# A change to a kernel

A Trainium2 kernel in Tile. Each change is traced through the code before it is run; then its result is given, and at the end why.

## The inputs

From the reference program:

~~~python
kernel_name = 'mk_macaron_d2_jaxref_r8_d865b0'
~~~

The reference program's inputs, by name, type and shape:

~~~text
L0_attn_x: float32 [8, 256, 128]
L0_attn_Wq: float32 [128, 128]
L0_attn_Wk: float32 [128, 128]
L0_attn_Wv: float32 [128, 128]
L0_attn_Wo: float32 [128, 128]
L0_attn_Wbeta: float32 [16, 128]
L0_attn_rms_weight: float32 [128]
L0_ffn_gate_w: float32 [8, 128]
L0_ffn_gate_b: float32 [8]
L0_ffn_w1: float32 [8, 128, 512]
L0_ffn_b1: float32 [8, 512]
L0_ffn_w2: float32 [8, 512, 128]
L0_ffn_b2: float32 [8, 128]
L1_attn_w_qkv: float32 [128, 384]
L1_attn_w_out: float32 [128, 128]
L1_attn_b_out: float32 [128]
L1_attn_gamma: float32 [128]
L1_attn_beta: float32 [128]
L1_ffn_Wg: float32 [128, 8]
L1_ffn_W1: float32 [8, 128, 256]
L1_ffn_W2: float32 [8, 256, 128]
~~~

## The kernel

This version passes the check below. Parts that the changes do not touch are left out, as marked.

~~~python
from contextlib import ExitStack
import concourse.bass as bass
import concourse.tile as tile
from concourse.ap import dram_disjoint_views
from concourse import mybir
from concourse.masks import make_identity
from concourse._compat import with_exitstack
F32 = mybir.dt.float32
I32 = mybir.dt.int32
BF16 = mybir.dt.bfloat16
AF = mybir.ActivationFunctionType
ALU = mybir.AluOpType
AX = mybir.AxisListType
PSUM = bass.MemoryType.PSUM
DRAM = bass.MemoryType.DRAM
P = 128
B, S, D = 8, 256, 128
NH, HD = 16, 8
E = 8
SL = P // B
NT = S // SL
TB = 4
NB = NT // TB
BW = TB * P
CT = TB * SL
F0, F1 = 512, 256
CHUNKS = [(0, 3), (3, 4), (7, 4), (11, 3), (14, 2)]
BANKS = {"h": 3, "y": 2, "m": 2, "f": 1, "gates": 1}
CAP = B * S // E
SORTED = {"f0": 9, "f1": 8}
EPS = 1e-5
QSCALE = 1.0 / HD**0.5
LAGS = {"pe": 0.5, "act": 0.3, "dve": 0.2, "pool": 0.2, "sp": 2.5}
class Weave:
    def __init__(self, load, breathe):
        self.table, self.load = None, load
        self.breathe, self.run_of_rows = breathe, 0
        self.free = dict.fromkeys(("pe", "act", "dve", "pool", "sp"), 0.0)
        self.done = {}
        self.now = 0.0
        self.streams, self.at, self.nexts, self.ranks, self.rank = [], [], [], [], 0
    def also(self, engine, us, lag=0.2):
        self.free[engine] = max(self.now, self.free[engine]) + us
        return self.free[engine] + lag
    def mark(self, key, us=None):
        self.done[key] = self.now if us is None else us
    def spawn(self, stream, rank=None):
        self.ranks.append(self.rank if rank is None else rank)
        self.streams.append(stream)
        self.at.append(self.now)
        self.nexts.append(next(stream, None))
    def run(self, streams):
        for rank, s in streams:
            self.spawn(s, rank)
        streams, at, nexts = self.streams, self.at, self.nexts
        while any(n is not None for n in nexts):
            best = None
            for i, n in enumerate(nexts):
                if n is None:
                    continue
                if n[0] in self.free:
# ... lines 62 to 66 left out
                else:
                    continue
                if best is None or (start, -self.ranks[i], at[i]) < best[:3]:
                    best = start, -self.ranks[i], at[i], i
            if best is None:
                raise RuntimeError([(st.__name__, n) for st, n in zip(streams, nexts) if n])
            start, _, _, i = best
            self.rank = self.ranks[i]
            if nexts[i][0] in self.free:
                engine, us, lag, table = nexts[i] + (None, None, LAGS[nexts[i][0]], None)[len(nexts[i]) :]
                if engine == "pool":
                    if start > self.free["pool"] + 1.0:
# ... lines 79 to 95 left out
def kernel_body(ctx: ExitStack, tc: tile.TileContext, a: dict, out: bass.AP):
    nc = tc.nc
    act, dve, pe, pool = nc.scalar, nc.vector, nc.tensor, nc.gpsimd
    const = ctx.enter_context(tc.tile_pool(name="const", bufs=1))
    work = ctx.enter_context(tc.tile_pool(name="work", bufs=2))
    small = ctx.enter_context(tc.tile_pool(name="small", bufs=3))
    psum = {}
    x = const.tile([P, NT, D], F32, name="x")
    first = CHUNKS[0][1]
    nc.sync.dma_start(out=x[:, :first, :], in_=a["x"][:, :first, :])
    def load(name, cols, queue=nc.sync):
        t = const.tile([P, cols], F32, name=f"w_{name}")
        queue.dma_start(out=t, in_=a[name])
        return t
# ... lines 110 to 112 left out
    ident = const.tile([P, P], F32, name="ident")
    make_identity(nc, ident)
    ones = const.tile([P, P], F32, name="ones")
    pool.memset(ones, 1.0)
    mean_col = const.tile([P, 1], F32, name="mean_col")
    pool.memset(mean_col, 1.0 / D)
    minus_half = const.tile([P, 1], F32, name="minus_half")
    pool.memset(minus_half, -0.5)
    rev = const.tile([P, E], F32, name="rev")
    for e in range(E):
        pool.memset(rev[:, e : e + 1], float(E - e))
    earlier = const.tile([P, P], F32, name="earlier")
# ... lines 125 to 128 left out
    row = const.tile([P, 4], I32, name="row")
    pool.iota(row, pattern=[[0, 4]], base=0, channel_multiplier=1)
    col = const.tile([P, 4], I32, name="col")
    pool.iota(col, pattern=[[1, 4]], base=0, channel_multiplier=0)
    part = const.tile([P, 4], F32, name="part")
    x1 = const.tile([P, NT, D], F32, name="x1")
    pool.memset(x1[:, : (NT + E) // 2, :], 0.0)
    rows0 = load("rows0", 5 * D + NH + 1, act)
    wqT, wkT, wvT, woT, b2 = (rows0[:, i * D : (i + 1) * D] for i in range(5))
    b2 = b2[:E, :]
    wbT, rms_w = rows0[:, 5 * D : 5 * D + NH], rows0[:, 5 * D + NH :]
    rows1 = const.tile([P, 7 * D + E], F32, name="w_rows1")
    wq1, wk1, wv1, w_out, b_out, gamma, beta = (rows1[:, i * D : (i + 1) * D] for i in range(7))
    Wg = rows1[:, 7 * D :]
    def slots_of(n, k=2):
        return (k * n * P + E * (P - 1)) // P
    def bank(tag, k, shape, name):
        return psum["pool"].tile(shape, F32, tag=f"{tag}{k % BANKS[tag]}", name=name, bufs=1)
    def bc(t, n):
        return t.unsqueeze(len(t.shape)).to_broadcast([*t.shape, n])
    def bc_mid(t, n):
        return t.unsqueeze(1).to_broadcast([t.shape[0], n, t.shape[1]])
    def woven(dram, moe, pools):
        scan_room = pools.enter_context(ExitStack())
        scan = scan_room.enter_context(tc.tile_pool(name="scan", bufs=2))
        def breathe():
            pool.tensor_tensor(breath, breath, minus_half.to_broadcast([P, 2]), ALU.pow)
# ... lines 156 to 158 left out
        xd = dram.tile([B, S, D], F32, name="xd", tag="xd", bufs=1)
        n_f = F0 // P
        n_c = len(CHUNKS)
        def vec(n):
            return "dve", 0.07 + 0.00105 * n, 0.14
        tile_no = const.tile([P, slots_of(NT)], F32, name="tile_no")
# ... lines 165 to 168 left out
        before = const.tile([E, 2, E], F32, name="before")
        pool.memset(before, 1.0)
        pool.affine_select(
            out=before[:, 1, :], in_=before[:, 1, :], compare_op=ALU.is_ge, fill=0.0, base=0,
            pattern=[[1, E]], channel_multiplier=-1,
        )
        ones16, earlier16 = (const.tile([P, P], BF16, name=name) for name in ("ones16", "earlier16"))
        before16 = const.tile([E, 2, E], BF16, name="before16")
        breath = const.tile([P, 2], F32, name="breath")
        def constants():
# ... lines 179 to 181 left out
            yield vec(E)
            dve.tensor_copy(before16[:, 1, :], before[:, 1, :])
            yield vec(P)
            dve.tensor_copy(ones16, ones)
# ... lines 186 to 198 left out
        heads_of = const.tile([P, NH], F32, name="heads_of")
# ... lines 200 to 205 left out
        tiny = const.tile([P, 1], F32, name="tiny")
        pool.memset(tiny, 1e-30)
        sooner = const.tile([P, E, E], I32, name="sooner")
# ... lines 209 to 213 left out
        order = const.tile([P, 2], F32, name="order")
        for k in range(2):
            pool.memset(order[:, k : k + 1], float(k))
        centred = const.tile([P, 2, E], F32, name="centred")
# ... lines 218 to 222 left out
        is_sorted = set(calls) - {("in", 0), ("out", n_c - 1)}
        unsorted = [key for key in calls if key not in is_sorted]
        chosen = {}
        sizes = {key: n for key, (_, n) in calls.items()}
        sizes.update(SORTED)
        sorted_tiles = {key: slots_of(sizes[key]) for key in calls if key in is_sorted}
        places = {key: i % 2 for i, key in enumerate(sorted_tiles)}
        rooms = list(sorted_tiles.values())[:2]
        for i in range(2):
            sorted_tiles[f"f{i}"] = slots_of(SORTED[f"f{i}"], 1)
            places[f"f{i}"] = 2 + i
            rooms.append(sorted_tiles[f"f{i}"])
        SQRT, SILU, EXP, GELU = (f"{f}_and_others" for f in ("sqrt", "silu", "exp", "gelu"))
        def inverse_root(v, eps, n, name, tag, bufs):
            ve = small.tile([P, n], F32, name=f"ve{name}", tag=f"rstd{tag}", bufs=bufs)
            yield vec(n)
            dve.tensor_scalar(ve, v, eps, None, ALU.add)
            yield "pool", 0.4 + 0.17 * n
            rs = small.tile([P, n], F32, name=f"rs{name}", tag=f"rs{tag}", bufs=bufs)
            pool.tensor_tensor(rs, ve, minus_half.to_broadcast([P, n]), ALU.pow)
            return rs
        def statistics(src, n, name, tag, bufs=1):
            mv = small.tile([P, n, 2], F32, name=f"mv{name}", tag=f"mv{n}{tag}", bufs=bufs)
            for i in range(n):
                st = small.tile([P, 6], F32, name=f"st{name}_{i}", tag="st", bufs=4)
                yield vec(D)
                dve.bn_stats(st, src[:, i, :])
                yield vec(8)
                dve.bn_aggr(mv[:, i, :], st)
            rs = yield from inverse_root(mv[:, :, 1], EPS, n, name, f"{n}{tag}", bufs)
            off = small.tile([P, n], F32, name=f"off{name}", tag=f"off{n}{tag}", bufs=bufs)
            yield vec(n)
            dve.scalar_tensor_tensor(off, mv[:, :, 0], -1.0, rs, ALU.mult, ALU.mult)
            return rs, off
        def layer_norm(dst, src, n, name, tag, bufs=1):
            rs, off = yield from statistics(src, n, name, tag, bufs)
            yield from normalized(dst, src, n, rs, off)
        def normalized(dst, src, n, rs, off):
            for i in range(n):
                yield "act", 0.28, 0.05
                act.activation(
                    dst[:, i, :], src[:, i, :], AF.Identity, bias=off[:, i : i + 1],
                    scale=rs[:, i : i + 1],
                )
        most = max(*SORTED.values(), *(n for _, n in calls.values()))
        def flat(shape, n, name, tag, dt, bufs, nt=None):
            size = 1
            for m in shape[1:]:
                size *= m
            top = TB if n <= TB else most
            room = size // nt * slots_of(top) if nt and size % nt == 0 else size // n * top
            t = moe.tile([P, room], dt, name=name, tag=f"{tag}{top}", bufs=bufs if top == TB else 1)[:, :size]
            return t if len(shape) == 2 else t.rearrange("p (a b) -> p a b", b=shape[2])
# ... lines 276 to 309 left out
        def centring(i, w):
            b = yield from acquire("m")
            yield "pe", 0.2
            pg = bank("m", b, [P, E], f"pgm{i}")
            pe.matmul(pg, lhsT=ones, rhs=w, start=True, stop=True)
            yield vec(E)
            dve.scalar_tensor_tensor(centred[:, i], pg, -1.0 / D, w, ALU.mult, ALU.add)
            mark(("free", "m", b))
            mark(("centred", i))
        def logits(xT, w, m, name):
            b = yield from acquire("m")
            yield "pe", 0.2 * m
            pl = bank("m", b, [P, TB, E], f"pl{name}")
            for i in range(m):
                pe.matmul(pl[:, i, :], lhsT=xT[:, i * P : (i + 1) * P], rhs=w, start=True, stop=True)
            return b, pl
        def transposed(src, m, name, tag):
            b = yield from acquire("m")
            yield "pe", 0.15 * m
            pt = bank("m", b, [P, TB, P], f"pt{name}")
            for i in range(m):
                pe.transpose(pt[:, i, :], src[:, i, :], ident)
            yield "act", 0.1 + 0.13 * m
            xT = work.tile([P, BW], F32, name=f"xT{name}", tag=tag)[:, : m * P]
            act.copy(xT, pt[:, :m].rearrange("p a b -> p (a b)"))
            mark(("free", "m", b))
            return xT
        def gates(key):
# ... lines 338 to 341 left out
            def own(shape, tag, dt=F32):
                return flat(shape, n, f"{tag}{name}", tag, dt, 1)
            def kept(shape, tag):
                return flat(shape, n, f"{tag}{name}", f"{tag}k", F32, 2)
# ... lines 346 to 348 left out
                def norms():
                    rs, off = yield from statistics(xs, n, name, "g")
                    c["rs"] = rs
                    mark(("statistics", key))
                    yield from normalized(xn, xs, n, rs, off)
                    mark(("normalized", key))
# ... lines 355 to 363 left out
                    dve.tensor_tensor(lg[:, g : g + m, :], pl[:, :m], bc(c["rs"][:, g : g + m], E), ALU.mult)
# ... lines 365 to 376 left out
            for g in range(0, n, TB):
                m = min(TB, n - g)
                big = [
                    moe.tile([P, TB, E, E], F32, name=f"big{name}_{g}_{k}", tag=f"big{k}", bufs=1)[:, :m]
# ... lines 381 to 421 left out
        def turned_gates(key, g, m):
# ... lines 423 to 432 left out
            gT = work.tile([E, BW], F32, name=f"gT{name}_{g}", tag="gT", bufs=1)
# ... lines 434 to 450 left out
        def route(key, then=None, meanwhile=None):
            c = chosen[key]
            n = sizes[key]
            K = c["o"].shape[1]
# ... lines 455 to 457 left out
            def own(shape, tag, dt=F32):
                return flat(shape, n, f"{tag}{name}", tag, dt, 1, nt)
            def kept(shape, tag, dt=I32):
                return flat(shape, n, f"{tag}{name}", f"{tag}k", dt, 2, nt)
# ... lines 462 to 475 left out
            over = moe.tile([E, most], F32, name=f"over{name}", tag="over", bufs=1)[:, :n]
# ... lines 477 to 480 left out
            tiles = moe.tile([E, 1], F32, name=f"tiles{name}", tag="tiles", bufs=1)
            yield vec(n)
            dve.tensor_reduce(tiles, over, AX.X, ALU.add)
            tb = moe.tile([E, P], BF16, name=f"tb{name}", tag="tb", bufs=1)
# ... lines 485 to 492 left out
            sel = moe.tile([P, 2, most, E], F32, name=f"sel{name}", tag="sel", bufs=1)[:, :K, :n, :]
# ... lines 494 to 534 left out
        def dram_rows(i, nt):
            rows = [
                nc.dram_tensor(f"rows_{i}_{k}", [nt * P, D], F32, kind="Internal").ap() for k in range(2)
            ]
            return rows
        def clearing():
            for k, ((rows, _), us) in enumerate(zip(buffers, (15.0, 45.0, 300.0, 340.0))):
                yield "until", us
                n = rows.shape[0] // P
                for r in range(0, n, (NT + E) // 2):
                    m = min(n - r, (NT + E) // 2)
                    yield "sp", 0.4, 2.0
                    sync.dma_start(
                        out=rows[r * P : (r + m) * P].rearrange("(p w) d -> p w d", p=P), in_=x1[:, :m, :]
                    )
                mark(("clear", k))
        buffers = [dram_rows(i, nt) for i, nt in enumerate(rooms)]
        dram_of = {key: buffers[i] for key, i in places.items()}
        WB = 8
        W2 = moe.tile([P, E, F0], F32, name="W2", tag="W2", bufs=1)
# ... lines 555 to 558 left out
        def experts_of(key, t, engine):
            m = min(TB, sorted_tiles[key] - t)
            _, values = nc.values_load_multi_w_load_instructions(
                chosen[key]["te"][0:1, t : t + m], engines=[engine], min_val=0, max_val=E - 1,
                skip_runtime_bounds_check_because="the kernel clamps it",
            )
            return values
        def loading():
            for key in [*calls, *("f0", "f1")]:
# ... lines 568 to 570 left out
                for t in range(sorted_tiles[key] if sort else E):
                    k = len(loaded)
                    if key in calls or t % 2 == 0:
# ... lines 574 to 576 left out
                        room = moe.tile([P, F0 + n_f], F32, name=f"w{k}", tag="w", bufs=WB)
# ... lines 578 to 599 left out
        def take():
            yield "weights", taken[0]
            taken[0] += 1
            return loaded[taken[0] - 1]
        def release():
            mark(("released", released[0]))
            released[0] += 1
        def first(w, f):
            return w[:, f * P : (f + 1) * P]
        def second(e, f):
            if isinstance(e, int):
                return W2[:, e, f * D : (f + 1) * D]
            return W2[:, bass.ds(e, 1), f * D : (f + 1) * D].rearrange("p e d -> p (e d)")
        def second1(e, f):
            cols = slice(F1 + f * D, F1 + (f + 1) * D)
            if isinstance(e, int):
                return l1["W"][:, e, cols]
            return l1["W"][:, bass.ds(e, 1), cols].rearrange("p e d -> p (e d)")
        def bias(w, f):
            return w[:, F0 + f : F0 + f + 1]
        banks = dict.fromkeys(BANKS, 0)
        def claim(tag):
            banks[tag] += 1
            return banks[tag] - 1
        def acquire(tag):
            k = claim(tag)
            if k >= BANKS[tag]:
                yield "free", tag, k - BANKS[tag]
            return k
        def hidden(name):
            return work.tile([P, BW], F32, name=name, tag="h", bufs=2 * F0 // P)
        def emptying(k, us, f, table=None):
            yield "act", us, 0.3, table
            f()
            mark(("free", "h", k))
# ... lines 635 to 661 left out
                        def relu(h=h, ph=ph, w=w, f=f):
                            act.activation(h[:, : n * P], ph[:, : n * P], AF.Relu, bias=bias(w, f))
# ... lines 664 to 692 left out
        XB = 3
        def fetching():
            k = 0
            for key, nt in sorted_tiles.items():
                yield "routed", key
                for t in range(0, nt, TB):
# ... lines 699 to 702 left out
                    xs = moe.tile([P, TB, D], F32, name=f"xs{k}", tag="xs", bufs=XB)
# ... lines 704 to 710 left out
        def experts(key):
# ... lines 712 to 717 left out
            def turn(g):
                if g * TB < nt:
# ... lines 720 to 728 left out
                    xT = moe.tile([P, TB, P], F32, name=f"xT{name}_{g}", tag="xsT", bufs=2)
                    weave.spawn(emptying(k, 0.6, lambda: act.copy(xT[:, :m], pt[:, :m])))
                    turned[g] = xT, k
            def store(k, y, py, t, m):
                yield "act", 0.6
                act.copy(y[:, :m], py[:, :m])
                mark(("free", "y", k))
                yield "sp", 0.4, 3.5
                t0 = t - m + 1
                sync.dma_start(
                    out=ys[t0 * P : (t + 1) * P].rearrange("(q p) d -> p q d", p=P), in_=y[:, :m]
                )
                if t == nt - 1:
                    mark(("computed", key))
            sums = {}
            of = second if key in calls else second1
            def second_of(t, e, h, k):
# ... lines 746 to 756 left out
                if t % TB == TB - 1 or t == nt - 1:
                    m = t % TB + 1
                    y = moe.tile([P, TB, D], F32, name=f"y{name}_{t}", tag="y")
# ... lines 760 to 775 left out
                def relu(h=h, ph=ph, w=w):
                    for f in range(n_f):
                        act.activation(h[:, f, :], ph[:, f, :], AF.Relu, bias=bias(w, f))
                def gelu(h=h, ph=ph):
                    act.activation(h, ph, AF.Gelu)
# ... lines 781 to 789 left out
        YG = 10
        BY_VECTOR = ("in", 1), ("out", n_c - 3), ("out", n_c - 2)
        def combining(key, parts):
# ... lines 793 to 797 left out
            def joined(what, g, m):
# ... lines 799 to 823 left out
                for i in range(m):
                    gates = moe.tile([P, 2, P], F32, name=f"dg{name}_{g}_{i}", tag="dg")
# ... lines 826 to 845 left out
            def back():
                for part in parts:
                    yield from joined(*part)
            weave.spawn(back())
            for j in range(2 * n):
# ... lines 851 to 853 left out
                y = moe.tile([P, D], F32, name=f"yg{name}_{j}", tag="yg", bufs=YG)
# ... lines 855 to 862 left out
        MB = 6
        SOON = 0, 1
        def preparing():
            for c in range(n_c):
                yield "x", ("in", c)
                yield from prepare(c)
        def prepare(c):
# ... lines 870 to 872 left out
            xn = work.tile([P, TB, D], F32, name=f"xn{name}", tag="xn0", bufs=1)
# ... lines 874 to 889 left out
            xT = scan.tile([P, BW], F32, name=f"xT{name}", tag="xTs", bufs=1)
# ... lines 891 to 893 left out
            def by_batch(t):
                return t.rearrange("p b (c s) -> p c b s", s=SL)
            def relayout(i, pp, m, f, free, t):
# ... lines 897 to 901 left out
                sp = scan.tile([m, BW], F32, name=f"sp{name}_{i}", tag=f"sp{i % 2 if i < 3 else i}", bufs=1)
# ... lines 903 to 913 left out
                dt = dram.tile([B, m, ct], F32, name=f"dt{name}_{i}", tag=f"dt{i}_{ct}")
# ... lines 915 to 924 left out
            def project(i, wT, m, f, t):
                k = yield from acquire("h")
                yield "pe", 0.22 * n, 0.05
                pp = bank("h", k, [m, BW], f"pp{name}_{i}")
                pe.matmul(pp[:, :w], lhsT=wT, rhs=xT[:, :w], start=True, stop=True)
                weave.spawn(relayout(i, pp, m, f, ("free", "h", k), t))
            norms_of = {}
            def norm(i, sp):
# ... lines 933 to 935 left out
                sq = scan.tile([P, BW], F32, name=f"sq{name}_{i}", tag="sq", bufs=1)
# ... lines 937 to 948 left out
                dn = dram.tile([B, NH, ct], F32, name=f"dn{name}_{i}", tag=f"dn{i}_{ct}")
# ... lines 950 to 952 left out
                t = small.tile([P, CT], F32, name=f"nr{name}_{i}", tag="nr")[:, :ct]
# ... lines 954 to 956 left out
            def root_of(i, t):
                sq = scan.tile([P, BW], F32, name=f"sq{name}_{i}", tag="sq", bufs=1)
# ... lines 959 to 965 left out
                ss = small.tile([P, CT], F32, name=f"ss{name}_{i}", tag="ss")[:, :ct]
# ... lines 967 to 969 left out
                nr = small.tile([P, CT], F32, name=f"nr{name}_{i}", tag="nr")[:, :ct]
                act.activation(nr, ss, AF.Sqrt, bias=tiny)
                norms_of[i] = nr
            def inverse(i, t):
# ... lines 974 to 979 left out
                ne = small.tile([P, CT], F32, name=f"ne{name}_{i}", tag="ne")[:, :ct]
                yield vec(ct)
                dve.tensor_scalar(ne, nr, 1e-6, None, ALU.add)
                ri = small.tile([P, CT], F32, name=f"ri{name}_{i}", tag="ri")[:, :ct]
# ... lines 984 to 988 left out
            k, v, q = (scan.tile([P, HD, CT], F32, name=f"t{name}_{i}", tag=f"t{i}", bufs=1)[:, :, :ct] for i in range(3))
            bt = scan.tile([P, CT], F32, name=f"bt{name}", tag="bt")[:, :ct]
# ... lines 991 to 1004 left out
            kn = scan.tile([P, CT, HD + 1], F32, name=f"kn{name}", tag="kn")[:, :ct]
# ... lines 1006 to 1009 left out
            kb = scan.tile([P, CT, HD], F32, name=f"kb{name}", tag="kb")[:, :ct]
            half = small.tile([P, CT], F32, name=f"half{name}", tag="half", bufs=2)[:, :ct]
# ... lines 1012 to 1015 left out
            prepared[c] = kn, kb, v
            if not c:
                weave.spawn(making_room(c, v))
            mark(("prepared", c))
            weave.spawn(queries(c, q, inverse))
        def making_room(c, v):
# ... lines 1022 to 1024 left out
            for i in range(n):
# ... lines 1026 to 1028 left out
                M = scan.tile([P, SL, HD, HD + 1], F32, name=f"M{name}_{i}", tag="M", bufs=MB)
# ... lines 1030 to 1033 left out
        def queries(c, q, inverse):
            n = CHUNKS[c][1]
            inv = yield from inverse(2, q)
            qn = scan.tile([P, CT, HD], F32, name=f"qns{c}", tag="qn")[:, : n * SL]
            yield "pool", 0.2 + 0.3 * n
            pool.tensor_tensor(qn, q.rearrange("p h t -> p t h"), bc(inv, HD), ALU.mult)
            prepared[c, "q"] = qn
            mark(("queries", c))
        def scanning():
            last = None
            for c in range(n_c):
                yield "room", CHUNKS[c][0]
                yield "prepared", c
                last = yield from steps(c, last)
        def steps(c, last):
# ... lines 1049 to 1051 left out
            end = small.tile([P, HD, HD], F32, name=f"end{c}", tag="end", bufs=2)
            def M(t):
                return states[t0 + t // SL][:, t % SL] if t < ct else end
# ... lines 1055 to 1059 left out
            def e_of(t, mk):
                e = small.tile([P, HD], F32, name=f"e{c}_{t}", tag="e")
                dve.tensor_reduce(e, mk, AX.X, ALU.add)
                return e
            def mk_of(t, name):
                mk = small.tile([P, HD, HD + 1], F32, name=f"mk{c}_{name}", tag="mk")
                dve.tensor_tensor(mk, M(t), bc_mid(kn[:, t + 1], HD), ALU.mult)
                return mk
            m0 = small.tile([P, HD, HD], F32, name=f"m0{c}", tag="u")
# ... lines 1069 to 1071 left out
            r = small.tile([P, HD], F32, name=f"r{c}_0", tag="r")
            dve.tensor_tensor(r, m0k, v[:, :, 0], ALU.subtract)
            for t in range(ct):
# ... lines 1075 to 1077 left out
                if more:
                    yield "dve", 0.09, 0.0
                    rk = small.tile([P, HD], F32, name=f"rk{c}_{t}", tag="rk")
                    dot = small.tile([P, 1], F32, name=f"dot{c}_{t}", tag="dot")
# ... lines 1082 to 1085 left out
                u = small.tile([P, HD, HD], F32, name=f"u{c}_{t}", tag="u")
# ... lines 1087 to 1092 left out
                if more:
                    yield "dve", 0.1, 0.05
                    r = small.tile([P, HD], F32, name=f"r{c}_{t + 1}", tag="r")
# ... lines 1096 to 1102 left out
        def finishing():
            for c in range(n_c):
                yield from finish(c)
        def finish(c):
# ... lines 1107 to 1109 left out
            o = scan.tile([P, BW], F32, name=f"o{name}", tag="o", bufs=1)
            o = o[:, : n * P].rearrange("p (d t) -> p d t", d=HD)
            yield "queries", c
            for i in range(n):
# ... lines 1114 to 1116 left out
                M = states.pop(t0 + i)
                ts = slice(i * SL, (i + 1) * SL)
                qm = scan.tile([P, SL, HD, HD], F32, name=f"qm{name}_{i}", tag="qm")
# ... lines 1120 to 1129 left out
            do = dram.tile([P, HD, ct], F32, name=f"do{name}", tag=f"do{ct}")
            sync.dma_start(out=do, in_=o)
            yield "sp", 0.4, 4.2
            ot = scan.tile([P, BW], F32, name=f"ot{name}", tag="ot", bufs=1)
# ... lines 1134 to 1136 left out
            oT = scan.tile([P, TB, B, SL], F32, name=f"oT{name}", tag="oT", bufs=1)
            act.copy(oT[:, :n], ot.rearrange("p b (c s) -> p c b s", s=SL))
            yield "act", 0.2 + 0.13 * n
            o2 = scan.tile([P, TB, B, SL], F32, name=f"o2{name}", tag="o2", bufs=1)
# ... lines 1141 to 1143 left out
            for i in range(n):
# ... lines 1145 to 1147 left out
                )
            ri = yield from inverse_root(pr[:, :n], 1e-6, n, name, f"{n}o", 1)
            yield "pe", 0.23 * n
            pw = bank("f", 0, [P, TB, D], f"pw{name}")
# ... lines 1152 to 1161 left out
        def routing():
            for key in calls:
                if key == ("in", 1):
                    weave.spawn(centring(0, gwT))
                if key == ("in", 1):
                    yield ("constants",)
                if key[0] == "out":
                    yield "finished", key[1]
                    if key[1] > 1:
                        yield "x", ("out", key[1] - 2)
                yield from gates(key)
        def tensor():
            for key in calls:
                yield from experts(key) if key in is_sorted else dense(key)
        def adds():
            for key in calls:
                if key not in is_sorted:
                    yield from adding(key)
        def combines():
            for key in calls:
                if key == ("in", 2):
                    yield from combining(
                        key, [(("in", c), t - t0, n) for c, (t, n) in enumerate(CHUNKS) if c > 1]
                    )
                elif key in is_sorted:
                    yield from combining(key, [(key, 0, calls[key][1])])
        likely = {}
        def like(c, p0):
# ... lines 1190 to 1193 left out
            def own(shape, tag):
                if tag == "p":
                    return p0[:, t0 : t0 + n]
                if last:
                    return one(shape, f"{tag}{name}")
                return one([P, NT, *shape[2:]], f"{tag}{name}", f"c{tag}")[:, :n]
            mv = small.tile([P, TB, 2], F32, name=f"mv{name}", tag="mv4h")[:, :n]
            for i in range(n):
                st = small.tile([P, 6], F32, name=f"st{name}_{i}", tag="st", bufs=4)
                yield vec(D)
                dve.bn_stats(st, xs[:, i, :])
                yield vec(8)
                dve.bn_aggr(mv[:, i, :], st)
            xT = yield from transposed(xs, n, name, "xTTrue")
            b, pl = yield from logits(xT, centred[:, 1], n, name)
            rs = yield from inverse_root(mv[:, :, 1], EPS, n, name, f"{n}h", 3)
            lg = own([P, n, E], "gate")
            yield vec(n * E)
            dve.tensor_tensor(lg, pl[:, :n], bc(rs, E), ALU.mult)
            mark(("free", "m", b))
            yield from softmax(lg, n, own)
            mark(("liked", c))
        def liking():
# ... lines 1217 to 1220 left out
            pd = dram.tile([B, S, E], F32, name="pd", tag="pd", bufs=1)
# ... lines 1222 to 1235 left out
        def moving():
# ... lines 1237 to 1239 left out
            for c, (t0, n) in enumerate(CHUNKS):
# ... lines 1241 to 1248 left out
                for half in range(2):
                    if not t0 < (half + 1) * NT // 2 <= t0 + n:
                        continue
                    yield "sp", 0.4, 2.5
                    sync.dma_start(
                        out=x1.rearrange("p (b q) d -> p q b d", q=2)[:, half],
                        in_=xd[:, half * P : (half + 1) * P, :].rearrange("b s d -> s b d"),
                    )
                    mark(("x1", half), weave.now + 2.5)
        l1 = {}
        def opening():
            yield "finished", n_c - 1
            scan_room.close()
            l1["room"] = pools.enter_context(tc.tile_pool(name="layer1", bufs=2))
# ... lines 1263 to 1275 left out
        def one(shape, name, tag=None, bufs=1, dt=F32):
            return l1["room"].tile(shape, dt, name=name, tag=tag or name, bufs=bufs)
        GROUPS = {
            "f0": [[2 * b + q for b in range(*bs)] for q, bs in ((0, (0, 4)), (0, (4, B)), (1, (0, 3)), (1, (3, 6)), (1, (6, B)))],
            "f1": [list(range(i, i + TB)) for i in range(0, NT, TB)],
        }
        FEW = {"f0": (1, 3, 4), "f1": (2, 3)}
        ALL = {"f0": (0, 2), "f1": (0, 1)}
        def few_of(key):
            return range(NT - SORTED[key], NT)
        def tiles_of(t, g):
            return t[:, g[0] : g[-1] + 1 : g[1] - g[0]]
        def heads(key):
            yield "room", "layer1"
            c = chosen[key] = dict(xT={})
            if key == "f1":
                c["lg"] = one([P, NT, E], f"lg{key}", "lg")
            c["xn"] = moe.tile([P, most * D], F32, name=f"xn{key}", tag=f"xn{most}", bufs=1)[
                :, : SORTED[key] * D
            ].rearrange("p (n d) -> p n d", d=D)
            for k, g in enumerate(GROUPS[key]):
                weave.spawn(head(key, k, g))
            if key == "f1":
                for k in range(len(GROUPS[key])):
                    yield "head", key, k
            yield from choosing(key)
        def head(key, k, g):
            c = chosen[key]
            if key == "f0":
                yield "x1", GROUPS[key][k][0] % 2
            else:
                yield "attended", g[0] // 2
                yield "attended", g[-1] // 2
            size = len(g)
            dense_too = k in ALL[key]
            src = tiles_of(x1, g)
            name = f"{key}{k}"
            if dense_too:
                xn = moe.tile([P, TB * D], F32, name=f"xn{name}", tag=f"xn{TB}", bufs=1)[:, : size * D]
                xn = xn.rearrange("p (n d) -> p n d", d=D)
                m = ALL[key].index(k)
                yield "through", (unsorted[-2:] if key == "f0" else [("f0", 0), ("f0", 2)])[m]
                yield from head_norm(xn, src, c, k, name)
                xT = c["xT"][k] = yield from transposed(xn, size, name, "xTFalse")
                if key == "f1":
                    b, pl = yield from logits(xT, Wg, size, name)
                    yield vec(size * E)
                    dve.tensor_copy(tiles_of(c["lg"], g), pl[:, :size])
                    mark(("free", "m", b))
            elif key == "f0":
                rows = tiles_of(c["xn"], [t - NT + SORTED[key] for t in g])
                weave.spawn(head_norm(rows, src, c, k, name))
            else:
                rows = tiles_of(c["xn"], [t - NT + SORTED[key] for t in g])
                weave.spawn(head_norm(rows, src, c, k, name))
                yield "centred", 1
                xT = yield from transposed(src, size, name, "xTTrue")
                b, pl = yield from logits(xT, centred[:, 1], size, name)
                yield "rs", name
                yield vec(size * E)
                dve.tensor_tensor(tiles_of(c["lg"], g), pl[:, :size], bc(c["rs", k], E), ALU.mult)
                mark(("free", "m", b))
            mark(("head", key, k))
        def head_norm(xn, src, c, k, name):
            m = src.shape[1]
            mv = small.tile([P, TB, 2], F32, name=f"mv{name}", tag="mv4h")[:, :m]
            for i in range(m):
                st = small.tile([P, 6], F32, name=f"st{name}_{i}", tag="st", bufs=4)
                yield vec(D)
                dve.bn_stats(st, src[:, i, :])
                yield vec(8)
                dve.bn_aggr(mv[:, i, :], st)
            rs = c["rs", k] = yield from inverse_root(mv[:, :, 1], EPS, m, name, f"{m}h", 3)
            mark(("rs", name))
            for i in range(m):
                yield vec(D)
                dve.tensor_scalar(
                    xn[:, i, :], src[:, i, :], mv[:, i, 0:1], rs[:, i : i + 1], ALU.subtract, ALU.mult
                )
            mark(("xn", name))
        def choosing(key):
            c = chosen[key]
            after = dict(took="ex", sc="sd", fe="barred", fr="ex")
            def own(shape, tag, dt=F32):
                return one(shape, f"{tag}{key}", f"c{after.get(tag, tag)}", dt=dt)
            yield ("masks",)
            if key == "f0":
                yield "likely", 0
                p = likely["p"]
# ... lines 1365 to 1367 left out
            thr = small.tile([P, E], F32, name=f"thr{key}", tag="thr")
# ... lines 1369 to 1371 left out
            def many(t, k):
                return t.unsqueeze(2).to_broadcast([P, k, half, E])
            for rnd in range(10):
                cand = small.tile([P, 7, E], F32, name=f"cand{key}_{rnd}", tag="cand")
# ... lines 1376 to 1383 left out
                def sums(h, pc=pc, ge=ge, rnd=rnd):
                    yield "pe", 0.3, 0.25
                    for t in range(h * half, (h + 1) * half):
                        pe.matmul(pc, lhsT=all_ones, rhs=ge[:, :, t], start=t == 0, stop=t == NT - 1)
                    mark(("counted", key, rnd, h))
# ... lines 1389 to 1398 left out
                ok = small.tile([P, 8, E], F32, name=f"ok{key}_{rnd}", tag="ok")
# ... lines 1400 to 1405 left out
                thr = small.tile([P, E], F32, name=f"thr{key}_{rnd}", tag="thr")
                yield vec(8 * E)
                dve.tensor_reduce(thr, ok.rearrange("p k e -> p e k"), AX.X, ALU.max)
            if key == "f0":
                yield "likely", 1
                p = likely["p1"]
# ... lines 1412 to 1443 left out
            yield from first_largest(sc, NT, own([P, NT], "fm"), oh, own)
            o = oh[:, NT - SORTED[key] :, :]
            c.update(both=o, o=o.unsqueeze(1))
            for k in FEW[key]:
                yield "xn", f"{key}{k}"
            mark(("normalized", key))
            def gating():
                gate = own([P, NT, E], "gate")
                yield vec(P)
                dve.scalar_tensor_tensor(gate, oh, 0.5, p, ALU.mult, ALU.mult)
                c["gate"] = gate
                mark(("gate", key))
                mine = own([P, SORTED[key]], "mine")
                yield vec(SORTED[key] * E)
                dve.tensor_reduce(mine, gate[:, NT - SORTED[key] :], AX.X, ALU.add)
                c["mine"] = mine
                mark(("mine", key))
            yield from route(key, meanwhile=gating())
        def everyone(key):
            n_f = F1 // P
            before = None
            yield ("through", unsorted[-1]) if key == "f0" else ("weights of", 4 * B - 1)
            c = chosen[key]
            order = [(k, e) for k in ALL[key] for e in range(E)]
            for n, (k, e) in enumerate(order + [(None, None)]):
                hs = []
                m = len(GROUPS[key][k]) if k is not None else 0
                if e == 0:
                    yield "head", key, k
                if before:
                    yb = yield from acquire("y")
                    py = bank("y", yb, [P, TB, D], f"py{key}_{n}")
                for f in range(n_f):
                    if k is not None:
                        hb = yield from acquire("h")
                        yield "pe", 0.1 + 0.22 * m, 0.2
# ... lines 1480 to 1485 left out
                        def gelu(h=h, ph=ph):
                            act.activation(h, ph, AF.Gelu)
                        weave.spawn(emptying(hb, 0.2 + 0.1 * m, gelu, GELU))
                        hs.append((h, hb))
                    if before:
                        mb = len(GROUPS[key][before[2]])
                        for i in range(f * mb // n_f, (f + 1) * mb // n_f):
                            for b in before[1]:
                                yield "free", "h", b
                            yield "pe", 0.5, 0.2
                            for ff in range(n_f):
                                pe.matmul(
                                    py[:, i, :], lhsT=before[0][ff][:, i * P : (i + 1) * P],
                                    rhs=second1(before[3], ff), start=ff == 0, stop=ff == n_f - 1,
                                )
                if before:
                    weave.spawn(settling(key, py, yb, before[2], before[3], n), 3 if ("gate", key) in weave.done else None)
                if e == E - 1:
                    mark(("through", (key, k)))
                before = [h for h, _ in hs], [b for _, b in hs], k, e
        SHARED = 12
        added = {}
        kept = dict.fromkeys(("f0", "f1"), 0)
        def settling(key, py, yb, k, e, n):
            c = chosen[key]
            m = len(GROUPS[key][k])
            src = py
            waits = ("gate", key) not in weave.done
            if waits:
                i = kept[key]
                kept[key] += 1
                if key == "f1" and i >= E:
                    yield "weighed", 4 * B - 1
                yield "act", 0.2 + 0.1 * m, 0.15
# ... lines 1520 to 1525 left out
            yield "gate", key
            for i, t in enumerate(GROUPS[key][k]):
                yield "dve", 0.28, 0.0
                dve.scalar_tensor_tensor(
                    x1[:, t, :], src[:, i, :], c["gate"][:, t, e : e + 1], x1[:, t, :], ALU.mult, ALU.add
                )
            if not waits:
                mark(("free", "y", yb))
            added[key, k] = added.get((key, k), 0) + 1
            if added[key, k] == E:
                for t in GROUPS[key][k]:
                    mark(("moved", key, t))
        def returning(key):
# ... lines 1539 to 1543 left out
            def back():
                for j, t in enumerate(tiles):
                    yield "got", key, j
                    yield "dve", 0.35, 0.0
                    dve.scalar_tensor_tensor(
                        x1[:, t, :], got.pop(j), c["mine"][:, j : j + 1], x1[:, t, :], ALU.mult, ALU.add
                    )
                    mark(("moved", key, t))
            weave.spawn(back())
            for j in range(len(tiles)):
                yield "pool", 1.27, 0, "rows" if key == "f0" else None
                y = moe.tile([P, D], F32, name=f"yg{key}_{j}", tag="yg", bufs=YG)
                pool.indirect_dma_start(
# ... lines 1557 to 1561 left out
        def storing():
            for b in range(B):
                yield "moved", "f1", 2 * b
                yield "moved", "f1", 2 * b + 1
                yield "sp", 0.4
                sync.dma_start(
                    out=out[b].rearrange("(q s) d -> s q d", s=P), in_=x1[:, 2 * b : 2 * b + 2, :]
                )
        H1 = HD + 1
        SCORE_BANKS = ["h", "m", "h", "f", "h", "m"]
        s_no = [0]
        made, vs, relued = {}, [], {}
        def s_bank(shape, name):
            return (yield from s_banks([(shape, name)]))[0]
        def s_banks(wanted):
            got = []
            for _ in wanted:
                tag = SCORE_BANKS[s_no[0] % len(SCORE_BANKS)]
                s_no[0] += 1
                got.append((tag, claim(tag)))
            for tag, k in got:
                if k >= BANKS[tag]:
                    yield "free", tag, k - BANKS[tag]
            return [
                (bank(tag, k, shape, name), ("free", tag, k)) for (tag, k), (shape, name) in zip(got, wanted)
            ]
        def projecting():
# ... lines 1589 to 1597 left out
            for b in range(B):
                for t in (2 * b, 2 * b + 1):
                    yield "moved", "f0", t
                if b > 1:
                    yield "weighed", 4 * b - 5
# ... lines 1603 to 1605 left out
        def project(b):
            xn = one([P, 2, D], f"xna{b}", "xna", 2)
            yield from layer_norm(xn, x1[:, 2 * b : 2 * b + 2], 2, f"a{b}", "a")
            pt, free = yield from s_bank([P, 2, P], f"pta{b}")
            yield "pe", 0.35, 0.2
# ... lines 1611 to 1619 left out
            if b == B - 1:
                xs = x1[:, 2 * b : 2 * b + 2, :]
                yield "pool", 0.75
                pool.tensor_tensor(xs, xs, bc_mid(beta, 2), ALU.add)
# ... lines 1624 to 1652 left out
        def scoring():
            for n in range(4 * B):
# ... lines 1655 to 1657 left out
                if n == 0:
                    for t in GROUPS["f0"][ALL["f0"][1]]:
                        yield "moved", "f0", t
                if n == 4:
                    yield "all of", "f0"
                if n > 2:
                    yield "weighed", n - 3
# ... lines 1665 to 1679 left out
        def relu_of(n, g, ps, free, w, left):
            if g % 2:
                yield "act", 0.55, 0.1
                act.activation(w, ps, AF.Relu)
            else:
                yield "dve", 0.65, 0.1
                dve.tensor_scalar(w, ps, 0.0, None, ALU.max)
            mark(free, weave.now - 0.6)
            left[0] -= 1
            if not left[0]:
                mark(("weights of", n))
        def weighing():
# ... lines 1692 to 1716 left out
        def summing(b, j, pa, yb, sums):
            yield "act", 0.58, 0.15
            act.copy(sums[:, j - 1 : j + 1, :], pa)
            mark(("free", "y", yb))
            if j == 3:
                weave.spawn(attended(b, sums), 3)
        def attended(b, sums):
            xb = made[b][3]
            on = one([P, 2, NH, HD], f"on{b}", "on", 2)
            for qc in range(2):
# ... lines 1727 to 1734 left out
                den = small.tile([P, 4, 4], F32, name=f"den{b}_{qc}", tag="den")
                yield vec(16)
                dve.tensor_scalar(den, pq[:, :, :, HD], 1e-6, None, ALU.add)
                rd = small.tile([P, 4, 4], F32, name=f"rd{b}_{qc}", tag="rd")
# ... lines 1739 to 1763 left out
            if b == B - 1:
                mv = small.tile([P, 2, 2], F32, name=f"mvy{b}", tag="mvl")
                for i in range(2):
                    st = small.tile([P, 6], F32, name=f"sty{b}_{i}", tag="st", bufs=4)
# ... lines 1768 to 1802 left out
    with tc.tile_pool(name="psum", bufs=2, space=PSUM) as psum["pool"], tc.tile_pool(
        name="dram", bufs=2, space=DRAM
    ) as dram, tc.tile_pool(name="moe", bufs=2) as moe, ExitStack() as pools, tc.manual_schedule(
# ... lines 1806 to 1822 left out
    def wide(v):
        return np.broadcast_to(v, (P, v.shape[-1]))
# ... lines 1825 to 1845 left out
def kernel(**inputs):
# ... lines 1847 to 1850 left out
    for name, v in _layout(inputs).items():
        arrays[f"in_{name}_dram"] = v
        args[name] = nc.dram_tensor(
            f"in_{name}_dram", v.shape, mybir.dt.from_np(v.dtype), kind="ExternalInput"
        ).ap()
    out = nc.dram_tensor("out_0_dram", (B, S, D), F32, kind="ExternalOutput").ap()
# ... lines 1857 to 1861 left out
~~~

## The check

Each version is built for the chip and then run in the instruction-level simulator with its race detector on. The run must end, and the outputs must be finite and agree with the reference within bounds. A version can fail by a data race, a semaphore race, a deadlock, NaN or inf, wrong values, a read of memory that it has not written, or a refusal by the build. The simulator fills memory that was never written with NaN and refuses most reads of bytes that still belong to an earlier tile. Tile gives a tile its slot at its first write; tiles of one tag take their slots in the order in which the code first writes them, while other ready work may be reordered; a deadlock over slots is found when the kernel is built. The race detector takes semaphore waits and drains, with what follows from them, as order. Queue order serves between TensorE's matmuls and transposes, except in the row-tile case below; on another engine it does not order a compute instruction's write after an earlier compute instruction's read, whatever the distance. It also counts as data races, when nothing orders them, two engines on one PSUM bank and 32-partition quadrant, reads included; two matmuls from different row tiles of one tiling mode into one bank and quadrant; and two Pool instructions in which different Q7 cores both read or both write the same 16 partitions, the cores being counted from each operand's start partition. A wait on an engine's compute instruction covers its earlier compute instructions. Most reads of SBUF or PSUM bytes last written under another tensor's name are refused, padding included.

## Change 1, to the kernel above

~~~diff
--- before.py
+++ after.py
@@ -27,7 +27,7 @@
 CHUNKS = [(0, 3), (3, 4), (7, 4), (11, 3), (14, 2)]
 BANKS = {"h": 3, "y": 2, "m": 2, "f": 1, "gates": 1}
 CAP = B * S // E
-SORTED = {"f0": 9, "f1": 8}
+SORTED = {"f0": 10, "f1": 8}
 EPS = 1e-5
 QSCALE = 1.0 / HD**0.5
 LAGS = {"pe": 0.5, "act": 0.3, "dve": 0.2, "pool": 0.2, "sp": 2.5}
@@ -1197,7 +1197,7 @@
                 if last:
                     return one(shape, f"{tag}{name}")
                 return one([P, NT, *shape[2:]], f"{tag}{name}", f"c{tag}")[:, :n]
-            mv = small.tile([P, TB, 2], F32, name=f"mv{name}", tag="mv4h")[:, :n]
+            mv = small.tile([P, TB, 2], F32, name=f"mv{name}", tag="mv4l", bufs=2)[:, :n]
             for i in range(n):
                 st = small.tile([P, 6], F32, name=f"st{name}_{i}", tag="st", bufs=4)
                 yield vec(D)
@@ -1206,7 +1206,7 @@
                 dve.bn_aggr(mv[:, i, :], st)
             xT = yield from transposed(xs, n, name, "xTTrue")
             b, pl = yield from logits(xT, centred[:, 1], n, name)
-            rs = yield from inverse_root(mv[:, :, 1], EPS, n, name, f"{n}h", 3)
+            rs = yield from inverse_root(mv[:, :, 1], EPS, n, name, f"{n}l", 2)
             lg = own([P, n, E], "gate")
             yield vec(n * E)
             dve.tensor_tensor(lg, pl[:, :n], bc(rs, E), ALU.mult)
@@ -1276,11 +1276,11 @@
         def one(shape, name, tag=None, bufs=1, dt=F32):
             return l1["room"].tile(shape, dt, name=name, tag=tag or name, bufs=bufs)
         GROUPS = {
-            "f0": [[2 * b + q for b in range(*bs)] for q, bs in ((0, (0, 4)), (0, (4, B)), (1, (0, 3)), (1, (3, 6)), (1, (6, B)))],
+            "f0": [[2 * b + q for b in range(*bs)] for q in range(2) for bs in ((0, 3), (3, 6), (6, B))],
             "f1": [list(range(i, i + TB)) for i in range(0, NT, TB)],
         }
-        FEW = {"f0": (1, 3, 4), "f1": (2, 3)}
-        ALL = {"f0": (0, 2), "f1": (0, 1)}
+        FEW = {"f0": (1, 2, 4, 5), "f1": (2, 3)}
+        ALL = {"f0": (0, 3), "f1": (0, 1)}
         def few_of(key):
             return range(NT - SORTED[key], NT)
         def tiles_of(t, g):
@@ -1302,7 +1302,7 @@
         def head(key, k, g):
             c = chosen[key]
             if key == "f0":
-                yield "x1", GROUPS[key][k][0] % 2
+                yield "x1", k // 3
             else:
                 yield "attended", g[0] // 2
                 yield "attended", g[-1] // 2
@@ -1314,7 +1314,7 @@
                 xn = moe.tile([P, TB * D], F32, name=f"xn{name}", tag=f"xn{TB}", bufs=1)[:, : size * D]
                 xn = xn.rearrange("p (n d) -> p n d", d=D)
                 m = ALL[key].index(k)
-                yield "through", (unsorted[-2:] if key == "f0" else [("f0", 0), ("f0", 2)])[m]
+                yield "through", (unsorted[-2:] if key == "f0" else [("f0", k0) for k0 in ALL["f0"]])[m]
                 yield from head_norm(xn, src, c, k, name)
                 xT = c["xT"][k] = yield from transposed(xn, size, name, "xTFalse")
                 if key == "f1":
@@ -1464,10 +1464,10 @@
             before = None
             yield ("through", unsorted[-1]) if key == "f0" else ("weights of", 4 * B - 1)
             c = chosen[key]
+            m = len(GROUPS[key][ALL[key][0]])
             order = [(k, e) for k in ALL[key] for e in range(E)]
             for n, (k, e) in enumerate(order + [(None, None)]):
                 hs = []
-                m = len(GROUPS[key][k]) if k is not None else 0
                 if e == 0:
                     yield "head", key, k
                 if before:
@@ -1488,8 +1488,7 @@
                         weave.spawn(emptying(hb, 0.2 + 0.1 * m, gelu, GELU))
                         hs.append((h, hb))
                     if before:
-                        mb = len(GROUPS[key][before[2]])
-                        for i in range(f * mb // n_f, (f + 1) * mb // n_f):
+                        for i in range(f * m // n_f, (f + 1) * m // n_f):
                             for b in before[1]:
                                 yield "free", "h", b
                             yield "pe", 0.5, 0.2
~~~

### Trace

**Step 1. The diff, in order.**
- `SORTED["f0"]` 9 → 10: alters `most`, `sizes`, `sorted_tiles["f0"]`, `rooms`, the DRAM row buffers, `few_of`, `c["xn"]`, `mine`.
- `like`: `mv` moves from tag `mv4h` (pool default `bufs=3`) to `mv4l`, `bufs=2`.
- `like`: `inverse_root` tags go from `{n}h`, 3 to `{n}l`, 2, so `rstd{n}l` and `rs{n}l`.
- `GROUPS["f0"]`: six groups instead of five; `FEW` and `ALL` are renumbered.
- `head`: the key of the `x1` wait becomes `k // 3`.
- `head`: the `through` keys for f1 are built from `ALL["f0"]`.
- `everyone`: `m` is hoisted and fixed; `mb` is removed from the second-matmul loop.

**Step 2. Do the groups still cover every tile once?** NT = 256/16 = 16. The groups are k0 [0,2,4], k1 [6,8,10], k2 [12,14], k3 [1,3,5], k4 [7,9,11], k5 [13,15]. `ALL` (0,3) gives tiles 0 to 5. `FEW` (1,2,4,5) gives 6 to 15, ten tiles, and `few_of` is `range(6, 16)`. No tile is missed or added twice.

**Step 3. Slices.** `tiles_of` on [12,14] is `12:15:2`, on [13,15] it is `13:16:2`. For the `c["xn"]` rows the shift is `t - NT + SORTED[key]` = t − 6: [0,2,4], [6,8], [1,3,5], [7,9]. All ten rows of `xn` are written. `choosing` waits for `"xn", f"{key}{k}"` with k in 1, 2, 4, 5, and `head_norm` marks `("xn", name)` with the same names.

**Step 4. Is the `x1` half right?** k0 to k2 have q = 0 and k3 to k5 have q = 1, so `k // 3` equals the old `GROUPS[key][k][0] % 2`. The load of a half writes `"p (b q) d -> p q b d"` at `half`, which is tile 2b + half. The wait matches the data.

**Step 5. `through` keys.** `everyone("f0")` runs `order` over k = 0 then 3 and marks `("through", ("f0", 0))` and `("through", ("f0", 3))` at e = 7. f1 waits for just those two. Had the literal `("f0", 2)` stayed, the weave would have stalled; it did not stay. `scoring` reads `GROUPS["f0"][ALL["f0"][1]]`, now [1,3,5], the same tiles as before.

**Step 6. The hoisted `m` in `everyone`.** For f0 both dense groups have 3 tiles; for f1 both have 4. With n_f = 2 and m = 3: f = 0 gives `range(0, 1)`, f = 1 gives `range(1, 3)`, so py[:, 0..2] are written. In the closing trip k is None and m stays 3, but `if k is not None` guards the first matmuls. `settling` takes its own `m = len(GROUPS[key][k])` = 3. Lines 1480 to 1485 and 1520 to 1525 are left out.

**Step 7. Can the slots of `mv4h` deadlock?** Tags give 3 slots, and a tile lives from its first `bn_aggr` to the last `tensor_scalar` on DVE. A fourth tile first written among three live ones would wait on reads behind it on the same queue. `unsorted` holds `("in", 0)` and `("out", 4)`, so once half 0 is in, k0 need only have `("in", 0)` through: k0, k1, k2 run together, three slots. With half 1 come k3, k4, k5, again three. Half 1 is loaded at chunk (14, 2), half 0 at chunk (7, 4), so the two sets are a chunk or more apart unless the opening of layer 1 delays the first. That opening waits for `"finished", n_c - 1`, the last scan, ahead of the last chunk's dense experts and of the load of half 1. `like` formerly could be a fourth; it now has its own tag. Closed for the printed streams.

**Step 8. Is `bufs=2` enough in `like`?** Inside one stream `mv` is last read by the `tensor_scalar` into `ve`, before the next `like` of a sequential caller. Tags `rs3l` and `rstd3l` have chunks 0 and 3, `4l` has chunks 1 and 2, `2l` has chunk 4: never more than two tiles each, so these cannot wait. `mv4l` has five tiles over two slots, which needs at most two open at a time; the caller `liking` is partly left out. The names are written before they are read: `bn_aggr` writes `mv[:, i]` for all i < n, the pow writes `rs`.

**Step 9. `rs` tags of the heads.** Tag `3h` serves k0, k1, k3, k4 with 3 slots and at most two live per half; `2h` serves k2 and k5. f1 keeps `4h`, now without sharing.

**Step 10. Sizes from 10.** `slots_of(10, 1)` = (1280 + 1016)//128 = 17, formerly 16. Ten full tiles with eight experts need at most 17, so no row lands outside. `clearing` on 17: r = 0 takes 12, r = 12 takes 5; `x1[:, :12]` was zeroed. `flat` with n = 10, nt = 17: [10, 8] has size 80, 80 % 17 = 12, so room is 8·10 = 80; sizes in nt take 27 slots per unit against 17 used. For ("in", 2), `CHUNKS` from c = 2 sum to 9, which now gets rooms of 10. `tile_no` has 39 columns.

**Step 11. Does an odd count break `experts` or `loading`?** 17 leaves a last group with m = 1; `slots_of(9)` = 25 for a nine-tile call already ends in m = 1. `loading` opens a room at even t for f0 and f1; f1's 15 is odd already, and f1's own t starts at 0 with a new room. The release arithmetic in lines 568 to 599 is left out. `returning` opens 10 `yg` tiles on `YG = 10`, where `combining` already runs 2n of them over the same tag.

**Step 12. `moved` waits of `projecting`.** Before, tiles 0 to 6 were dense, so b = 0, 1, 2 were complete without sorted results; now 0 to 5, again b = 0, 1, 2. The claims of score banks by b keep their footing.

**Step 13. Operands and space.** No new operation appears; the strided views of two tiles keep dim 0 at 128 partitions. `xn{most}` grows by 512 bytes, `sel` by 64, the `l` tags by a few hundred. The growth is small and the total cannot be formed from the printed lines.

**Step 14. Forecast.** No fault was found. The riskiest access is the first `bn_aggr` of the third `mv4h` tile of a half; it is closed by three slots against k0, k1, k2 and by `tag="mv4l", bufs=2`. What remains is unseen: the caller of `like`, the weight-room release with 17 tiles, and the space left. A pass is forecast.

Verdict before the run: it passes the check (chance of passing: 77 in 100).

### Result

The version passed the check. It also gave the right result on a Trainium2 chip.

## Why change 1 passed

A near version deadlocked:

~~~text
DeadlockException: Deadlock detected!
Tile mvl0_8121 (needed by I-8131, InstBNStatsAggregate from kernel.py::1206) is waiting for a slot of tag 'mv4h' of pool 'small' (bufs=3); all of that tag's slots are held by mvf00_8057, mvf01_8053, mvf02_8055.
If the tiles on a line above must be live at the same time, raise bufs= for their tag or give some of them another tag.
  line 1856, in kernel: with tile.TileContext(nc) as tc:
~~~

From that version to this one:

~~~diff
--- before.py
+++ after.py
@@ -1198,5 +1198,5 @@
                     return one(shape, f"{tag}{name}")
                 return one([P, NT, *shape[2:]], f"{tag}{name}", f"c{tag}")[:, :n]
-            mv = small.tile([P, TB, 2], F32, name=f"mv{name}", tag="mv4h")[:, :n]
+            mv = small.tile([P, TB, 2], F32, name=f"mv{name}", tag="mv4l", bufs=2)[:, :n]
             for i in range(n):
                 st = small.tile([P, 6], F32, name=f"st{name}_{i}", tag="st", bufs=4)
@@ -1207,5 +1207,5 @@
             xT = yield from transposed(xs, n, name, "xTTrue")
             b, pl = yield from logits(xT, centred[:, 1], n, name)
-            rs = yield from inverse_root(mv[:, :, 1], EPS, n, name, f"{n}h", 3)
+            rs = yield from inverse_root(mv[:, :, 1], EPS, n, name, f"{n}l", 2)
             lg = own([P, n, E], "gate")
             yield vec(n * E)
~~~

The easiest place to break is tag `mv4h` in pool `small`, which has three slots. The new `GROUPS["f0"]` makes three heads of half 0, k0 to k2, where the passing kernel made two. `head_norm` opens one `mv` for each and holds it until the last `dve.tensor_scalar(` of that group, which needs `rs` from Pool. So the three can be live together and fill the tag.

In the near version `like` took its `mv` from the same tag. The message shows this: `mvl0_8121`, needed by I-8131, an `InstBNStatsAggregate`, waits while `mvf00_8057`, `mvf01_8053` and `mvf02_8055` hold every slot. Likely that `bn_aggr` stands on the vector engine ahead of the reads that would free a slot; the message does not print that order. The deadlock was found at build, so that version never reached a chip.

The line that keeps this version right is `tag="mv4l", bufs=2`: `like` no longer asks for one of those slots. In the earlier passing kernel the tag was shared too, but only [0,2,4,6] and [8,10,12,14] came with half 0, which left the third slot for `mvl0`. The rule, a fixed slot count per tag with a wait when all are held, comes from the message and the check's text.

The trace in hindsight. The forecast was right. Step 7 decided it: it counted k0, k1 and k2 on three slots and named `like` as the former fourth, which is the set that the near version's message prints.

The recounts hold: 2296 // 128 = 17 slots, 3576 // 128 = 27, 5112 // 128 = 39, and ten few tiles, 6 to 15. Step 7 left open whether the two halves overlap and did not count the four f1 heads on `mv4h`; the passing build settles both for this schedule. Step 8 rested on the partly printed `liking`, steps 6 and 11 on omitted lines of `everyone` and `loading`, and step 13 formed no space total. The build and the run close those doubts for this version.

To carry over. When a change splits work into more concurrent streams, count for each shared pool tag how many tiles can be live before any is last read, including other users of that tag. Here three heads filled `mv4h`, so `like` needed a tag of its own or a raised `bufs=` on the shared one.
